# A change to a kernel

A Trainium2 kernel in raw Bass. Each change is traced through the code before it is run; then its result is given, and at the end why.

## The inputs

From the reference program:

~~~python
kernel_name = 'mk_adj_seq_d1_adj_512_87d4fe'
~~~

The reference program's inputs, by name, type and shape:

~~~text
x: float32 [8192, 512]
adj: int32 [8192, 8192]
L0_gnn_W: float32 [512, 64]
L0_gnn_a: float32 [128, 1]
L0_gnn_fc_w: float32 [512, 64]
L0_gnn_fc_b: float32 [512]
L0_gnn_ln1_g: float32 [512]
L0_gnn_ln1_b: float32 [512]
L0_gnn_ln2_g: float32 [512]
L0_gnn_ln2_b: float32 [512]
L0_gnn_fc1_w: float32 [1024, 512]
L0_gnn_fc1_b: float32 [1024]
L0_gnn_fc2_w: float32 [512, 1024]
L0_gnn_fc2_b: float32 [512]
~~~

## The kernel

This version passes the check below. Parts that the changes do not touch are left out, as marked.

~~~python
from contextlib import ExitStack
import numpy as np
import concourse.bass as bass
from concourse import mybir
ALU = mybir.AluOpType
ACT = mybir.ActivationFunctionType
AX_X = mybir.AxisListType.X
RMAX = bass.bass_isa.ReduceOp.max
F32 = mybir.dt.float32
F32R = mybir.dt.float32r
BF16 = mybir.dt.bfloat16
I32 = mybir.dt.int32
P = 128
N = 8192
D = 512
F = D // 8
HID = 2 * D
SLOPE = 0.2
EPS = 1e-5
KT = D // P
HT = HID // P
NT = N // P
BLK = 512
NB = N // BLK
TB = BLK // P
PAIR = 2
NQ = NT // PAIR
RA = 4
RM = 2
RX = 4
SUB = 256
NS = BLK // SUB
TS = SUB // P
GROUP_CHAIN = 2
EPI_CHAIN = 6
MLP_CHAIN = 2
FC1_AT = (0, 0, 1, 2, 4, 6, 7, 9)
GELU_AT = (0, 1, 3, 6, 6, 9, 10, 11)
SPLIT_AT = (2, 4, 4, 7, 10, 11, 12, 13)
FC2_AT = (3, 6, 7, 9, 11, 11, 13, 14)
FC_AT = (5, 8)
X2_AT = (6, 9)
XN_AT = (6, 12)
XT_AT = (9, 12)
HI_AT = (10, 14)
LO_AT = (11, 15)
Y_AT = 15
STORE_AT = 5
LOAD_AT = 6
BIAS_AT = 6
HALF = NQ // NS
BIAS_MM_AT = 5
FC1_PREP_AT = 7
STAGE2_AT = 15
FC2_PREP_AT = 16
ROWS_AT = 24
BIAS3_AT = 26
def gat_layer(nc, x, adj_tiles, w, a, fc_wt, fc_b, ln1_g, ln1_b, ln2_g, ln2_b,
              fc1_wt, fc1_b, fc2_wt, fc2_b, ident_in, out):
    ctx = ExitStack()
    with ctx:
        def sb(name, shape, dt):
            return ctx.enter_context(nc.sbuf_tensor(name, shape, dt))
        def bank(name):
            return ctx.enter_context(nc.psum_tensor(name, [P, 512], F32))
        def sem(name):
            return ctx.enter_context(nc.semaphore(name))
        def early(names, shape):
            with ExitStack() as own:
                return [own.enter_context(nc.sbuf_tensor(name, shape, F32))[:, :, :] for name in names]
        xin = early([f"xin{i}" for i in range(RX)], [P, TB, D])
        wpos = sb("wpos", [P, NT, 2 * F], F32R)
        wneg = sb("wneg", [P, NT, 2 * F], F32R)
        full = early(["full_pos", "full_neg"], [P, NT, F])
# ... lines 75 to 85 left out
        ident = sb("ident", [P, P], F32)
        ones = sb("ones", [P, P], F32)
        negd = sb("negd", [P, NT], F32)
        den_pos = sb("den_pos", [P, NT, 3], BF16)
        den_neg = sb("den_neg", [P, NT, 3], BF16)
        mean_wh = sb("mean_wh", [P, 1], F32)
# ... lines 92 to 98 left out
        KIB = 256
        arena = sb("arena", [P, 46 * KIB], F32)
        def part(start, kib):
            return arena[:, start * KIB:(start + kib) * KIB]
# ... lines 103 to 105 left out
        ht = part(16, 8).rearrange("p (k n) -> p k n", k=KT)
        wht = part(24, 2)
        wh_all = part(26, 16).rearrange("p (t f) -> p t f", t=NT)
        sact = part(16, 2)[0:NT, 0:3 * P].rearrange("p (c n) -> p c n", c=3)
        adj_ring = part(0, 16).bitcast(I32).rearrange("p (r n) -> p r n", r=RA)
        sign_ring = part(16, 4).bitcast(BF16).rearrange("p (r n) -> p r n", r=RM)
        s_bc = part(20, 4).rearrange("p (r n) -> p r n", r=2)
# ... lines 113 to 123 left out
        small = part(42, 4)
        wsb = small[:, 0:KT * F].rearrange("p (k f) -> p k f", k=KT)
        a2 = sb("a2", [F, 2], F32)
        g1 = sb("g1", [P, KT], F32)
        b1 = sb("b1", [P, KT], F32)
        g2 = sb("g2", [P, KT], F32)
        b2 = sb("b2", [P, KT], F32)
        fc1b = sb("fc1b", [P, HT], F32)
        small = small[:, KT * F:].rearrange("p (a n) -> p a n", n=NT)
        sd = small[:, 0:2, :]
        sac = small[:, 2:5, :]
        cols = small[:, 5:9, :]
        bd = small[:, 9:11, :]
        dmax = sb("dmax", [P, 2], F32)
        warm = sb("warm", [P, 2], F32)
        no_nb = sb("no_nb", [P, TB], F32)
        den1 = sb("den1", [P, TB], F32)
        rden = sb("rden", [P, TB], F32)
        sac_dram = nc.dram_tensor("sac_dram", (3, N), F32, kind="Internal").ap()
        banks = [bank(f"bank{i}") for i in range(8)]
        ps_t = banks[0:4]
        ps_wht = banks[4:6]
        ps_whj, ps_misc = banks[6:8]
        ps_sd = ps_whj[:, TB * F:]
        ps_pos, ps_neg, ps_den, ps_x = banks[0:4]
        ps_f = banks[4:6]
        ps_y = banks[6:8]
        consts_in = sem("consts_in")
# ... lines 152 to 155 left out
        hi_copied = sem("hi_copied")
        full_made = sem("full_made")
# ... lines 158 to 162 left out
        xin_in = [sem(f"xin_in{i}") for i in range(RX)]
        xin_free = sem("xin_free")
# ... lines 165 to 168 left out
        xt1 = sem("xt1")
        h1 = sem("h1")
        wht_ps = sem("wht_ps")
        wht_sb = sem("wht_sb")
        whj_ps = sem("whj_ps")
        whj_sb = sem("whj_sb")
        dmax_part = sem("dmax_part")
        dmax_all = sem("dmax_all")
        cols_set = sem("cols_set")
        exps_set = sem("exps_set")
        sact_ps = sem("sact_ps")
        sact_sb = sem("sact_sb")
        sac_out = sem("sac_out")
        mean_ps = sem("mean_ps")
        split_chain = sem("split_chain")
        phase1_done = sem("phase1_done")
        adj_in = [sem(f"adj_in{i}") for i in range(RA)]
        adj_free = sem("adj_free")
        s_in = [sem("s_in0"), sem("s_in1")]
        s_free = sem("s_free")
        ac_in = sem("ac_in")
        ac_free = sem("ac_free")
        sign_made = sem("sign_made")
        signed = sem("signed")
# ... lines 193 to 226 left out
        CONSTS = 10
        def has_store(ib, half):
            return not isinstance(ib, int) or 0 <= 2 * ib - 4 + half < 2 * NB - 2
# ... lines 230 to 236 left out
            emit(NB + 1, 1, False, ((True, False), (False, False)))
        @block.sync
        def _(sp):
            for dst, src in ((ident[:, :], ident_in),
                             (wsb, w.rearrange("(k p) n -> p k n", p=P)),
                             (a2[:, :], a),
                             (g1[:, :], ln1_g), (b1[:, :], ln1_b), (g2[:, :], ln2_g), (b2[:, :], ln2_b),
                             (fc1b[:, :], fc1_b),
                             (fcw2[0:F, :], fc_wt), (fcw2[F:P, :], fc_wt)):
                sp.dma_start(dst, src).then_inc(consts_in, 16)
            xg = x.rearrange("(g t p) n -> g p t n", t=TB, p=P)
            with sp.Fori(0, NB // RX) as gi:
                for par in range(RX):
                    g = gi * RX + par
                    sp.wait_ge(xin_free, g + 1)
                    sp.dma_start(xin[par], xg[bass.ds(g, 1)].rearrange("g p t n -> (g p) t n")
                                 ).then_inc(xin_in[par], 16)
            def load_adj(ib, q):
                sp.wait_ge(adj_free, ib * NQ + (q + 1))
                sp.dma_start(adj_ring[:, q % RA, :],
                             adj_tiles[bass.ds(ib, 1), q].rearrange("b p n -> (b p) n")
                             ).then_inc(adj_in[q % RA], 16)
            for q in range(RA):
                load_adj(0, q)
            sp.wait_ge(sact_sb, 3)
            for c in range(3):
                sp.dma_start(sac_dram[c].rearrange("(t p) -> t p", p=P), sact[:, c, :]).then_inc(sac_out, 16)
            sp.wait_ge(sac_out, 48)
            sp.dma_start(s_bc[:, 0, :], sac_dram[0:1, 0:BLK].broadcast_to([P, BLK])).then_inc(s_in[0], 16)
            xs = x.rearrange("(n t p) d -> n p t d", t=TS, p=P)
            os_ = out.rearrange("(n t p) d -> n p t d", t=TS, p=P)
            def block_sp(ib, par, attn, steps):
                first = isinstance(ib, int) and ib == 0
                for q in range(NQ):
                    half, c = divmod(q, HALF)
                    back, front = steps[half]
                    n = 2 * ib - 3 + half
                    if attn and not (first and q < RA):
                        load_adj(ib, q)
                    if first and q == RA:
                        sp.wait_ge(phase1_done, 1)
                        sp.dma_start(stage1, fc1_wt.rearrange("(k p) n -> p k n", p=P)).then_inc(stage1_in, 16)
                    if first and q == STAGE2_AT:
                        sp.wait_ge(stage1_read, 1)
                        sp.dma_start(stage2, fc2_wt.rearrange("(k p) n -> p k n", p=P)).then_inc(stage2_in, 16)
                    if first and q == ROWS_AT:
                        sp.wait_ge(stage2_read, 1)
                        sp.dma_start(fcb_bc, fc_b.broadcast_to([P, D])).then_inc(rows_in, 16)
                        sp.dma_start(xn[0:3, :], fc2_b.broadcast_to([3, D])).then_inc(rows_in, 16)
                    if attn and q == 3 * HALF // 4:
                        sp.wait_ge(ac_free, ib + 1)
                        for k, dst in ((1, a_bc), (2, c_bc)):
                            sp.dma_start(dst, sac_dram[k:k + 1, bass.ds(ib * BLK, BLK)]
                                         .broadcast_to([P, BLK])).then_inc(ac_in, 16)
                        sp.wait_ge(s_free, ib + 1)
                        nxt = (ib + 1) % NB
# ... lines 293 to 314 left out
        def _(pool):
            pool.memset(warm[:, :], 0.0).then_inc(consts_set, 1)
            pool.memset(ones[:, :], 1.0).then_inc(consts_set, 1)
            pool.memset(minus_half[:, :], -0.5).then_inc(consts_set, 1)
            pool.wait_ge(consts_set, 4)
            with pool.Fori(0, NB // 2) as gi:
                for par in range(2):
                    pool.wait_ge(var1, gi * 2 + (par + 1))
                    pool.tensor_tensor(rstd_2[:, par, :], var_eps[:, :], minus_half[:, :], ALU.pow
                                       ).then_inc(rstd1, 1)
            pool.wait_ge(dmax_part, 1)
            pool.partition_all_reduce(dmax[:, 1:2], dmax[:, 0:1], P, RMAX).then_inc(dmax_all, 1)
            pool.wait_ge(phase1_done, 1)
            def block_pool(ib, par, attn, steps):
                for half in range(NS):
                    back, front = steps[half]
                    n = 2 * ib - 3 + half
                    odd = half % 2
                    for c in range(HALF):
                        if front and c == BIAS_AT:
                            if isinstance(ib, int) and ib == 1:
                                pool.wait_ge(rows_in, 32)
                            pool.wait_ge(x_in[odd], ib * 16)
                            for t in range(TS):
                                pool.tensor_tensor(x2[odd][:, t, :], x2[odd][:, t, :], fcb_bc, ALU.add
                                                   ).then_inc(xb_made, 1)
                        for t in range(TS):
                            if front and c == X2_AT[t]:
                                pool.wait_ge(var2, n * TS + (TS + t + 1))
                                pool.tensor_tensor(rstd[:, t:t + 1], var_eps[:, t:t + 1],
                                                   minus_half[:, t:t + 1], ALU.pow).then_inc(rstd2, 1)
                        for h in range(HT):
                            if back and c == SPLIT_AT[h]:
                                pool.wait_ge(mhi_made, n * HT + (h + 1))
                                pool.tensor_tensor(m_lo[:, h % 2, :], gl[:, h % 2, :],
                                                   m_hi[:, h % 2, :].bitcast(F32), ALU.subtract
                                                   ).then_inc(m_made, 1)
            blocks(pool, block_pool)
        @block.scalar
        def _(act):
            act.sem_inc(masks, 2 * RM)
            act.sem_inc(whj_sb, 2)
            act.sem_inc(gelu_made, 2)
            act.wait_ge(consts_in, 16 * CONSTS)
            act.wait_ge(consts_set, 4)
            with act.Fori(0, NB // 2) as gi:
                for par in range(2):
                    g = gi * 2 + par
                    for k in range(KT):
                        act.wait_ge(xt1, g * KT + (k + 1))
                        act.activation(ht[:, k, :], ps_t[k][:, :], ACT.Identity, bias=b1[:, k:k + 1],
                                       scale=g1[:, k:k + 1]).then_inc(h1, 1)
                    act.wait_ge(wht_ps, g + 1)
                    act.wait_ge(whj_ps, g + 1)
                    act.copy(wht[0:F, :], ps_wht[par][0:F, :]).then_inc(wht_sb, 1)
                    act.wait_ge(whj_ps, g + 2)
                    act.copy(wh_all[:, bass.ds(g * TB, TB), :],
                             ps_whj[:, 0:TB * F].rearrange("p (t f) -> p t f", t=TB)).then_inc(whj_sb, 1)
                    act.copy(sd[:, :, bass.ds(g * TB, TB)],
                             ps_sd[:, 0:2 * TB].rearrange("p (t c) -> p c t", c=2)).then_inc(whj_sb, 1)
            act.wait_ge(cols_set, 4)
            act.activation(bd[:, 0, :], cols[:, 0, :], ACT.Exp).then_inc(exps_set, 1)
            act.activation(bd[:, 1, :], cols[:, 0, :], ACT.Exp, scale=SLOPE).then_inc(exps_set, 1)
            act.activation(sac[:, 1, :], cols[:, 2, :], ACT.Exp, scale=1 - SLOPE).then_inc(exps_set, 1)
            act.activation(sac[:, 2, :], cols[:, 3, :], ACT.Exp, scale=SLOPE - 1).then_inc(exps_set, 1)
            act.copy(sac[:, 0, :], sd[:, 0, :]).then_inc(exps_set, 1)
            act.wait_ge(full_made, 1)
            act.copy(wpos[:, :, 0:F], full[0]).then_inc(hi_copied, 1)
            act.wait_ge(sact_ps, 1)
            for c in range(3):
                act.copy(sact[:, c, :], ps_misc[0:NT, c * P:(c + 1) * P]).then_inc(sact_sb, 1)
            act.wait_ge(full_made, 2)
            act.copy(wneg[:, :, 0:F], full[1]).then_inc(hi_copied, 1)
            act.wait_ge(phase1_done, 1)
            def block_act(ib, par, attn, steps):
                act.activation(warm[:, 1:2], warm[:, 0:1], ACT.Gelu)
                for q in range(NQ):
                    half, c = divmod(q, HALF)
                    back, front = steps[half]
                    n = 2 * ib - 3 + half
                    if attn:
                        act.wait_ge(signed, ib * NQ + (q + 1))
                        act.wait_ge(masks_free, ib * NQ + (q + 1))
                        src = sign_ring[:, q % RM, :]
                        act.activation(mpos[:, q % RM, :], src, ACT.Relu, scale=2.0).then_inc(masks, 1)
                        act.activation(mneg[:, q % RM, :], src, ACT.Relu, scale=-2.0).then_inc(masks, 1)
                    for h in range(HT):
                        if back and c == GELU_AT[h]:
                            act.wait_ge(f_ps, n * HT + (h + 2))
                            act.wait_ge(m_made, n * HT + (h + 1))
                            act.activation(gl[:, h % 2, :], ps_f[h % 2][:, 0:SUB], ACT.Gelu,
                                           bias=fc1_bias[:, h:h + 1]).then_inc(gelu_made, 1)
                    for t in range(TS):
                        if front and c == HI_AT[t]:
                            act.wait_ge(xt2, n * TS + (TS + t + 2))
                            if t == 0:
                                act.wait_ge(f_ps, n * HT + (HT + 1))
                            act.copy(h2_hi[:, :, t * P:(t + 1) * P],
                                     ps_x[:, :].rearrange("p (k n) -> p k n", k=KT)).then_inc(h2hi_made, 1)
            blocks(act, block_act)
        @block.vector
        def _(dve):
            dve.memset(mean_wh[:, :], 0.0).then_inc(consts_set, 1)
            dve.sem_inc(xin_free, RX)
            dve.sem_inc(adj_free, RA)
            dve.sem_inc(ac_free, 1)
            dve.sem_inc(s_free, 1)
            dve.sem_inc(m_made, 2)
# ... lines 423 to 450 left out
            dve.wait_ge(whj_sb, 2 * NB + 2)
            dve.tensor_reduce(dmax[:, 0:1], sd[:, 1, :], AX_X, ALU.max).then_inc(dmax_part, 1)
            dve.tensor_scalar(negd[:, :], sd[:, 1, :], -1.0, None, ALU.mult).then_inc(split_chain, 1)
            dve.wait_ge(dmax_all, 1)
            dve.tensor_scalar(cols[:, 0, :], sd[:, 1, :], dmax[:, 1:2], None, ALU.subtract).then_inc(cols_set, 1)
            dve.tensor_scalar(cols[:, 1, :], sd[:, 0, :], dmax[:, 1:2], None, ALU.add).then_inc(cols_set, 1)
            dve.tensor_scalar(cols[:, 2, :], sd[:, 0, :], dmax[:, 1:2], 0.0, ALU.add, ALU.min).then_inc(cols_set, 1)
            dve.tensor_scalar(cols[:, 3, :], sd[:, 0, :], dmax[:, 1:2], 0.0, ALU.add, ALU.max).then_inc(cols_set, 1)
            dve.wait_ge(exps_set, 2)
            for c in range(2):
                dve.tensor_tensor(full[c], wh_all, bd[:, c, :].unsqueeze(2).broadcast_to([P, NT, F]), ALU.mult
                                  ).then_inc(full_made, 1)
            dve.wait_ge(exps_set, 5)
            step = 1
            for c, wdst, ddst in ((0, wpos, den_pos), (1, wneg, den_neg)):
                fac, rest = bd[:, c, :], cols[:, c, :]
                dve.tensor_copy(ddst[:, :, 0], fac).then_inc(split_chain, 1)
                step += 1
                dve.wait_ge(split_chain, step)
                dve.tensor_tensor(rest, fac, ddst[:, :, 0], ALU.subtract).then_inc(split_chain, 1)
                step += 1
                dve.wait_ge(split_chain, step)
                dve.tensor_copy(ddst[:, :, 1], rest).then_inc(split_chain, 1)
                step += 1
                dve.wait_ge(split_chain, step)
                dve.tensor_tensor(ddst[:, :, 2], rest, ddst[:, :, 1], ALU.subtract).then_inc(split_chain, 1)
                dve.wait_ge(hi_copied, c + 1)
                dve.tensor_tensor(wdst[:, :, F:2 * F], full[c], wdst[:, :, 0:F].bitcast(F32), ALU.subtract
                                  ).then_inc(split_chain, 1)
                step += 2
            dve.wait_ge(mean_ps, 1)
            dve.tensor_scalar(mean_wh[0:F, :], ps_wht[0][0:F, 0:1], 1.0 / N, None, ALU.mult).then_inc(split_chain, 1)
            dve.memset(ps_den[:, :], 0.0).then_inc(split_chain, 1)
            dve.wait_ge(split_chain, step + 2)
            dve.wait_ge(sac_out, 48)
            dve.sem_inc(phase1_done, 1)
            def prepare(q):
                if q == FC1_PREP_AT:
                    dve.wait_ge(bias_mm, 1)
                    dve.tensor_tensor(fc1_bias[:, :], ps_y[0][:, 0:HT], fc1b[:, :], ALU.add).then_inc(prep_chain, 1)
                    for k in range(KT):
                        dve.tensor_scalar(stage1[:, k, :], stage1[:, k, :], g2[:, k:k + 1], None, ALU.mult
                                          ).then_inc(prep_chain, 1)
                if q == FC1_PREP_AT + 2:
                    dve.wait_ge(prep_chain, 5)
                    dve.tensor_copy(fc1_hi[:, :, :], stage1).then_inc(prep_chain, 1)
                if q == FC1_PREP_AT + 4:
                    dve.wait_ge(prep_chain, 6)
                    dve.tensor_tensor(fc1_lo[:, :, :], stage1, fc1_hi[:, :, :].bitcast(F32), ALU.subtract
                                      ).then_inc(stage1_read, 1)
                if q == FC2_PREP_AT:
                    dve.wait_ge(stage2_in, 16)
                    dve.tensor_copy(fc2_hi[:, :, :], stage2).then_inc(prep_chain, 1)
                if q == FC2_PREP_AT + 2:
                    dve.wait_ge(prep_chain, 7)
                    dve.tensor_tensor(fc2_lo[:, :, :], stage2, fc2_hi[:, :, :].bitcast(F32), ALU.subtract
                                      ).then_inc(stage2_read, 1)
                if q == BIAS3_AT:
                    dve.wait_ge(rows_in, 32)
                    dve.memset(ones3, 1.0).then_inc(bias_chain, 1)
                    for p3 in range(3):
                        dve.tensor_copy(tail3, xn[0:3, :]).then_inc(bias_chain, 1)
                        dve.wait_ge(bias_chain, 1 + 3 * p3 + 1)
                        if p3 == 0:
                            dve.tensor_scalar(bias3[0:3, :], tail3, ident[0:3, 0:1], None, ALU.mult
                                              ).then_inc(bias_chain, 1)
                        else:
                            dve.scalar_tensor_tensor(out=bias3[0:3, :], in0=tail3, scalar=ident[0:3, p3:p3 + 1],
                                                     in1=bias3[0:3, :], op0=ALU.mult, op1=ALU.add
                                                     ).then_inc(bias_chain, 1)
                        dve.tensor_tensor(xn[0:3, :], xn[0:3, :], tail3, ALU.subtract).then_inc(bias_chain, 1)
                        dve.wait_ge(bias_chain, 1 + 3 * p3 + 3)
                    dve.sem_inc(bias3_made, 1)
            def s_loads(ib, par):
                if isinstance(ib, int):
                    return (ib // 2 + 1) * 16
                return (ib - par) * 8 + 16
            def sign(ib, par, q):
                dve.wait_ge(masks, ib * (2 * NQ) + (2 * q + 2))
                for u in range(PAIR):
                    j = PAIR * q + u
                    ins = dve.tensor_scalar(sign_ring[:, q % RM, u * BLK:(u + 1) * BLK], s_bc[:, par, :],
                                            negd[:, j:j + 1], 0.5, ALU.is_ge, ALU.subtract)
                ins.then_inc(sign_made, 1)
                if q == NQ - 1:
                    dve.wait_ge(sign_made, ib * NQ + NQ)
                    dve.sem_inc(s_free, 1)
            def mask_sign(ib, q):
# ... lines 539 to 541 left out
                dve.scalar_tensor_tensor(out=sign_ring[:, q % RM, :], in0=adj_ring[:, q % RA, :], scalar=0.0,
                                         in1=sign_ring[:, q % RM, :], op0=ALU.is_gt, op1=ALU.mult
                                         ).then_inc(signed, 1)
                dve.wait_ge(signed, k + 1)
                dve.sem_inc(adj_free, 1)
            def epilogue(ib, q):
                e = ib * EPI_CHAIN
                if q == 0:
                    dve.wait_ge(attn_ps, ib + 1)
                    dve.wait_ge(ac_in, ib * 32 + 32)
                    dve.wait_ge(comb_free, ib + 1)
                    dve.tensor_tensor(comb, a_bc, ps_pos[:, :], ALU.mult).then_inc(epi_chain, 1)
                    dve.tensor_tensor(tmp, c_bc, ps_neg[:, :], ALU.mult).then_inc(epi_chain, 1)
                    dve.wait_ge(epi_chain, e + 1)
                    h = P // 2
                    dve.tensor_tensor(a_bc[0:h, :], a_bc[0:h, :], ps_den[0:h, :], ALU.mult).then_inc(den_parts, 1)
                    dve.tensor_tensor(a_bc[h:P, :], c_bc[h:P, :], ps_den[h:P, :], ALU.mult).then_inc(den_parts, 1)
                if q == 1:
                    dve.wait_ge(den_parts, ib * 2 + 2)
                    dve.sem_inc(attn_ps_free, 1)
                    dve.wait_ge(epi_chain, e + 2)
                    dve.tensor_tensor(comb, comb, tmp, ALU.add).then_inc(epi_chain, 1)
                if q == 3:
                    dve.wait_ge(den_col, ib + 1)
                    dve.tensor_scalar(no_nb[:, :], ps_x[:, 0:TB], 0.0, None, ALU.is_equal).then_inc(epi_chain, 1)
                    dve.wait_ge(epi_chain, e + 4)
                    dve.tensor_tensor(den1[:, :], no_nb[:, :], ps_x[:, 0:TB], ALU.add).then_inc(epi_chain, 1)
                    dve.wait_ge(epi_chain, e + 5)
                    dve.sem_inc(den_col_read, 1)
                    dve.reciprocal(rden[:, :], den1[:, :]).then_inc(epi_chain, 1)
                if q == 5:
                    dve.wait_ge(den_sum, ib + 1)
                    dve.tensor_scalar(c_bc, ps_x[:, :], 0.0, None, ALU.is_equal).then_inc(den_read, 1)
                    dve.wait_ge(den_read, ib + 1)
                    dve.wait_ge(epi_chain, e + 6)
                    dve.scalar_tensor_tensor(out=comb, in0=c_bc, scalar=mean_wh[:, 0:1], in1=comb,
                                             op0=ALU.mult, op1=ALU.add).then_inc(comb_made, 1)
                    dve.wait_ge(comb_made, ib + 1)
                    dve.sem_inc(ac_free, 1)
# ... lines 581 to 604 left out
            def gelu_high(n, h):
                dve.wait_ge(gelu_made, n * HT + (h + 3))
                dve.wait_ge(m_free, n * HT + (h + 1))
                dve.tensor_copy(m_hi[:, h % 2, :], gl[:, h % 2, :]).then_inc(mhi_made, 1)
# ... lines 609 to 613 left out
            def block_dve(ib, par, attn, steps):
# ... lines 615 to 617 left out
                for q in range(NQ):
# ... lines 619 to 623 left out
                        if q + 1 < NQ:
                            sign(ib, par, q + 1)
                    if isinstance(ib, int) and ib == 0:
                        prepare(q)
                    if steps[0][1]:
                        epilogue(ib - 1, q)
                    for h in range(HT):
# ... lines 631 to 643 left out
        def _(pe):
# ... lines 645 to 652 left out
            def transpose_group(g, par, k):
                if k == 0:
                    pe.wait_ge(xn1, g + 1)
                for t in range(TB):
                    ins = pe.transpose(ps_t[k][:, t * P:(t + 1) * P], xin[par][:, t, k * P:(k + 1) * P],
                                       ident[:, :])
                ins.then_inc(xt1, 1)
                if k == KT - 1:
                    pe.wait_ge(xt1, g * KT + KT)
                    pe.sem_inc(xin_free, 1)
            def project(g, par, nxt):
                pe.wait_ge(wht_sb, g + 1)
                for k in range(KT):
                    pe.wait_ge(h1, g * KT + (k + 1))
                    ins = pe.matmul(ps_wht[par % 2][0:F, :], wsb[:, k, :], ht[:, k, :],
                                    start=(k == 0), stop=(k == KT - 1))
                    if k == KT - 1:
                        ins.then_inc(wht_ps, 1)
                    if nxt:
                        transpose_group(g + 1, (par + 1) % RX, k)
                pe.wait_ge(wht_sb, g + 3)
                pe.wait_ge(whj_sb, g * 2 + 2)
                for t in range(TB):
                    pe.matmul(ps_sd[:, 2 * t:2 * t + 2], wht[0:F, t * P:(t + 1) * P], a2[:, :],
                              start=True, stop=True)
                    ins = pe.transpose(ps_whj[:, t * F:(t + 1) * F], wht[0:F, t * P:(t + 1) * P],
                                       ident[0:F, 0:F])
                ins.then_inc(whj_ps, 1)
            for k in range(KT):
                transpose_group(0, 0, k)
            with pe.Fori(0, NB // RX - 1) as gi:
                for par in range(RX):
                    project(gi * RX + par, par, True)
            for par in range(RX):
                project(NB - RX + par, par, par < RX - 1)
            pe.wait_ge(exps_set, 5)
            for c in range(3):
                ins = pe.transpose(ps_misc[0:NT, c * P:(c + 1) * P], sac[:, c, :], ident[:, :])
            ins.then_inc(sact_ps, 1)
            pe.wait_ge(consts_set, 4)
            for t in range(NT):
                ins = pe.matmul(ps_wht[0][0:F, 0:1], wh_all[:, t, :], ones[:, 0:1], start=(t == 0), stop=(t == NT - 1))
            ins.then_inc(mean_ps, 1)
            def attention(ib, q):
                pe.wait_ge(masks, ib * (2 * NQ) + (2 * q + 6))
                if q == 0:
                    pe.wait_ge(attn_ps_free, ib + 1)
                r = q % RM
                for u in range(PAIR):
                    j = PAIR * q + u
                    cut = slice(u * BLK, (u + 1) * BLK)
                    pe.matmul(ps_pos[:, :], wpos[:, j, :], mpos[:, r, cut], start=(j == 0), stop=(j == NT - 1))
                    pe.matmul(ps_neg[:, :], wneg[:, j, :], mneg[:, r, cut], start=(j == 0), stop=(j == NT - 1))
                for c, (m, dw) in enumerate(((mpos, den_pos), (mneg, den_neg))):
                    for u in range(PAIR):
                        j = PAIR * q + u
                        o = 32 * (2 * c + u)
                        half = m[:, r, u * BLK:(u + 1) * BLK].bitcast(BF16)[:, 1::2]
                        ins = pe.matmul(ps_den[o:o + 3, :], dw[:, j, :], half, start=(q == 0), stop=(q == NQ - 1),
                                        tile_position=(0, o))
                ins.then_inc(masks_free, 1)
                if q == NQ - 1:
                    pe.wait_ge(masks_free, ib * NQ + (NQ + RM))
                    pe.sem_inc(attn_ps, 1)
# ... lines 717 to 769 left out
                if h == HT - 1:
                    pe.wait_ge(m_free, n * HT + (HT + 2))
                    pe.sem_inc(y_ps, 1)
            pe.wait_ge(phase1_done, 1)
            def block_pe(ib, par, attn, steps):
                for q in range(NQ):
                    half, c = divmod(q, HALF)
                    back, front = steps[half]
                    n = 2 * ib - 3 + half
                    for h in range(HT):
                        if back and c == FC2_AT[h]:
                            fc2(ib, n, h)
                        if back and c == FC1_AT[h]:
                            fc1(n, h)
                    if isinstance(ib, int) and ib == 0 and q == BIAS_MM_AT:
                        pe.wait_ge(stage1_in, 16)
                        for h in range(HT):
                            for k in range(KT):
                                ins = pe.matmul(ps_y[0][:, h:h + 1], stage1[:, k, h * P:(h + 1) * P],
                                                b2[:, k:k + 1], start=(k == 0), stop=(k == KT - 1))
                        ins.then_inc(bias_mm, 1)
                    if steps[0][1]:
                        denominators(ib - 1, q)
                    for t in range(TS):
                        if front and c == XT_AT[t]:
                            transpose_rows(n + 1, t)
                        if front and c == FC_AT[t]:
                            fc(ib - 1, n + 1, half, t)
                    if attn:
                        attention(ib, q)
            blocks(pe, block_pe)
def kernel(**inputs):
# ... lines 802 to 806 left out
    def columns(v):
        return v.reshape(-1, P).T
# ... lines 809 to 818 left out
    aps = {k: nc.dram_tensor("in_" + k, v.shape, mybir.dt.from_np(v.dtype), kind="ExternalInput").ap()
           for k, v in arrays.items()}
    out = nc.dram_tensor("out", (N, D), F32, kind="ExternalOutput").ap()
# ... lines 822 to 825 left out
~~~

## The check

Each version is built for the chip and then run in the instruction-level simulator with its race detector on. The run must end, and the outputs must be finite and agree with the reference within bounds. A version can fail by a data race, a semaphore race, a deadlock, NaN or inf, wrong values, a read of memory that it has not written, or a refusal by the build. The simulator fills memory that was never written with NaN and refuses most reads of bytes that still belong to an earlier tile.

## Change 1, to the kernel above

~~~diff
--- before.py
+++ after.py
@@ -49,12 +49,15 @@
 LOAD_AT = 6
 BIAS_AT = 6
 HALF = NQ // NS
-BIAS_MM_AT = 5
-FC1_PREP_AT = 7
-STAGE2_AT = 15
-FC2_PREP_AT = 16
-ROWS_AT = 24
-BIAS3_AT = 26
+WT = NT // 4
+WEIGHTS_AT = (0, 1, 3, 5)
+STAGE1_AT = 10
+BIAS_MM_AT = 11
+FC1_PREP_AT = 12
+STAGE2_AT = 20
+FC2_PREP_AT = 21
+ROWS_AT = 27
+BIAS3_AT = 29
 def gat_layer(nc, x, adj_tiles, w, a, fc_wt, fc_b, ln1_g, ln1_b, ln2_g, ln2_b,
               fc1_wt, fc1_b, fc2_wt, fc2_b, ident_in, out):
     ctx = ExitStack()
@@ -106,7 +109,7 @@
         ht = part(16, 8).rearrange("p (k n) -> p k n", k=KT)
         wht = part(24, 2)
         wh_all = part(26, 16).rearrange("p (t f) -> p t f", t=NT)
-        sact = part(16, 2)[0:NT, 0:3 * P].rearrange("p (c n) -> p c n", c=3)
+        sact = part(24, 2)[0:NT, 0:3 * P].rearrange("p (c n) -> p c n", c=3)
         adj_ring = part(0, 16).bitcast(I32).rearrange("p (r n) -> p r n", r=RA)
         sign_ring = part(16, 4).bitcast(BF16).rearrange("p (r n) -> p r n", r=RM)
         s_bc = part(20, 4).rearrange("p (r n) -> p r n", r=2)
@@ -131,10 +134,10 @@
         fc1b = sb("fc1b", [P, HT], F32)
         small = small[:, KT * F:].rearrange("p (a n) -> p a n", n=NT)
         sd = small[:, 0:2, :]
-        sac = small[:, 2:5, :]
+        ac = small[:, 2:4, :]
         cols = small[:, 5:9, :]
         bd = small[:, 9:11, :]
-        dmax = sb("dmax", [P, 2], F32)
+        dmax = sb("dmax", [P, 3], F32)
         warm = sb("warm", [P, 2], F32)
         no_nb = sb("no_nb", [P, TB], F32)
         den1 = sb("den1", [P, TB], F32)
@@ -145,6 +148,7 @@
         ps_wht = banks[4:6]
         ps_whj, ps_misc = banks[6:8]
         ps_sd = ps_whj[:, TB * F:]
+        ps_dt, ps_dmax, _, ps_s = ps_t
         ps_pos, ps_neg, ps_den, ps_x = banks[0:4]
         ps_f = banks[4:6]
         ps_y = banks[6:8]
@@ -173,17 +177,21 @@
         whj_ps = sem("whj_ps")
         whj_sb = sem("whj_sb")
         dmax_part = sem("dmax_part")
+        dmax_row = sem("dmax_row")
+        dmax_one = sem("dmax_one")
+        dmax_ps = sem("dmax_ps")
         dmax_all = sem("dmax_all")
         cols_set = sem("cols_set")
         exps_set = sem("exps_set")
-        sact_ps = sem("sact_ps")
+        s_ps = sem("s_ps")
+        ac_ps = sem("ac_ps")
         sact_sb = sem("sact_sb")
         sac_out = sem("sac_out")
         mean_ps = sem("mean_ps")
         split_chain = sem("split_chain")
-        phase1_done = sem("phase1_done")
+        low_made = sem("low_made")
+        weights_made = sem("weights_made")
         adj_in = [sem(f"adj_in{i}") for i in range(RA)]
-        adj_free = sem("adj_free")
         s_in = [sem("s_in0"), sem("s_in1")]
         s_free = sem("s_free")
         ac_in = sem("ac_in")
@@ -237,6 +245,8 @@
             emit(NB + 1, 1, False, ((True, False), (False, False)))
         @block.sync
         def _(sp):
+            xg = x.rearrange("(g t p) n -> g p t n", t=TB, p=P)
+            sp.dma_start(xin[0], xg[0]).then_inc(xin_in[0], 16)
             for dst, src in ((ident[:, :], ident_in),
                              (wsb, w.rearrange("(k p) n -> p k n", p=P)),
                              (a2[:, :], a),
@@ -244,25 +254,28 @@
                              (fc1b[:, :], fc1_b),
                              (fcw2[0:F, :], fc_wt), (fcw2[F:P, :], fc_wt)):
                 sp.dma_start(dst, src).then_inc(consts_in, 16)
-            xg = x.rearrange("(g t p) n -> g p t n", t=TB, p=P)
-            with sp.Fori(0, NB // RX) as gi:
+            for g in range(1, RX):
+                sp.dma_start(xin[g], xg[g]).then_inc(xin_in[g], 16)
+            with sp.Fori(1, NB // RX) as gi:
                 for par in range(RX):
                     g = gi * RX + par
-                    sp.wait_ge(xin_free, g + 1)
+                    sp.wait_ge(xin_free, g + (1 - RX))
                     sp.dma_start(xin[par], xg[bass.ds(g, 1)].rearrange("g p t n -> (g p) t n")
                                  ).then_inc(xin_in[par], 16)
             def load_adj(ib, q):
-                sp.wait_ge(adj_free, ib * NQ + (q + 1))
+                sp.wait_ge(signed, ib * NQ + (q + 1))
                 sp.dma_start(adj_ring[:, q % RA, :],
                              adj_tiles[bass.ds(ib, 1), q].rearrange("b p n -> (b p) n")
                              ).then_inc(adj_in[q % RA], 16)
             for q in range(RA):
                 load_adj(0, q)
+            sp.wait_ge(sact_sb, 1)
+            sp.dma_start(sac_dram[0].rearrange("(t p) -> t p", p=P), sact[:, 0, :]).then_inc(sac_out, 16)
+            sp.wait_ge(sac_out, 16)
+            sp.dma_start(s_bc[:, 0, :], sac_dram[0:1, 0:BLK].broadcast_to([P, BLK])).then_inc(s_in[0], 16)
             sp.wait_ge(sact_sb, 3)
-            for c in range(3):
+            for c in range(1, 3):
                 sp.dma_start(sac_dram[c].rearrange("(t p) -> t p", p=P), sact[:, c, :]).then_inc(sac_out, 16)
-            sp.wait_ge(sac_out, 48)
-            sp.dma_start(s_bc[:, 0, :], sac_dram[0:1, 0:BLK].broadcast_to([P, BLK])).then_inc(s_in[0], 16)
             xs = x.rearrange("(n t p) d -> n p t d", t=TS, p=P)
             os_ = out.rearrange("(n t p) d -> n p t d", t=TS, p=P)
             def block_sp(ib, par, attn, steps):
@@ -273,8 +286,9 @@
                     n = 2 * ib - 3 + half
                     if attn and not (first and q < RA):
                         load_adj(ib, q)
-                    if first and q == RA:
-                        sp.wait_ge(phase1_done, 1)
+                    if first and q == STAGE1_AT:
+                        sp.wait_ge(weights_made, NT // WT)
+                        sp.wait_ge(mean_ps, 1)
                         sp.dma_start(stage1, fc1_wt.rearrange("(k p) n -> p k n", p=P)).then_inc(stage1_in, 16)
                     if first and q == STAGE2_AT:
                         sp.wait_ge(stage1_read, 1)
@@ -284,6 +298,8 @@
                         sp.dma_start(fcb_bc, fc_b.broadcast_to([P, D])).then_inc(rows_in, 16)
                         sp.dma_start(xn[0:3, :], fc2_b.broadcast_to([3, D])).then_inc(rows_in, 16)
                     if attn and q == 3 * HALF // 4:
+                        if first:
+                            sp.wait_ge(sac_out, 48)
                         sp.wait_ge(ac_free, ib + 1)
                         for k, dst in ((1, a_bc), (2, c_bc)):
                             sp.dma_start(dst, sac_dram[k:k + 1, bass.ds(ib * BLK, BLK)]
@@ -322,9 +338,14 @@
                     pool.wait_ge(var1, gi * 2 + (par + 1))
                     pool.tensor_tensor(rstd_2[:, par, :], var_eps[:, :], minus_half[:, :], ALU.pow
                                        ).then_inc(rstd1, 1)
-            pool.wait_ge(dmax_part, 1)
-            pool.partition_all_reduce(dmax[:, 1:2], dmax[:, 0:1], P, RMAX).then_inc(dmax_all, 1)
-            pool.wait_ge(phase1_done, 1)
+            pool.wait_ge(whj_sb, 2 * NB + 2)
+            pool.wait_ge(exps_set, 2)
+            for p in range(NT // WT):
+                for c in range(2):
+                    tiles = slice(p * WT, (p + 1) * WT)
+                    pool.tensor_tensor(full[c][:, tiles, :], wh_all[:, tiles, :],
+                                       bd[:, c, tiles].unsqueeze(2).broadcast_to([P, WT, F]), ALU.mult
+                                       ).then_inc(full_made, 1)
             def block_pool(ib, par, attn, steps):
                 for half in range(NS):
                     back, front = steps[half]
@@ -357,43 +378,52 @@
             act.sem_inc(gelu_made, 2)
             act.wait_ge(consts_in, 16 * CONSTS)
             act.wait_ge(consts_set, 4)
-            with act.Fori(0, NB // 2) as gi:
+            def nodes_first(g):
+                act.wait_ge(whj_ps, g + 2)
+                act.copy(wh_all[:, bass.ds(g * TB, TB), :],
+                         ps_whj[:, 0:TB * F].rearrange("p (t f) -> p t f", t=TB)).then_inc(whj_sb, 1)
+                act.copy(sd[:, :, bass.ds(g * TB, TB)],
+                         ps_sd[:, 0:2 * TB].rearrange("p (t c) -> p c t", c=2)).then_inc(whj_sb, 1)
+            def project_act(g, par):
+                for k in range(KT):
+                    act.wait_ge(xt1, g * KT + (k + 1))
+                    act.activation(ht[:, k, :], ps_t[k][:, :], ACT.Identity, bias=b1[:, k:k + 1],
+                                   scale=g1[:, k:k + 1]).then_inc(h1, 1)
+                    if k == 2 and not (isinstance(g, int) and g == 0):
+                        nodes_first(g - 1)
+                act.wait_ge(wht_ps, g + 1)
+                act.copy(wht[0:F, :], ps_wht[par][0:F, :]).then_inc(wht_sb, 1)
+            for g in range(2):
+                project_act(g, g)
+            with act.Fori(1, NB // 2) as gi:
                 for par in range(2):
-                    g = gi * 2 + par
-                    for k in range(KT):
-                        act.wait_ge(xt1, g * KT + (k + 1))
-                        act.activation(ht[:, k, :], ps_t[k][:, :], ACT.Identity, bias=b1[:, k:k + 1],
-                                       scale=g1[:, k:k + 1]).then_inc(h1, 1)
-                    act.wait_ge(wht_ps, g + 1)
-                    act.wait_ge(whj_ps, g + 1)
-                    act.copy(wht[0:F, :], ps_wht[par][0:F, :]).then_inc(wht_sb, 1)
-                    act.wait_ge(whj_ps, g + 2)
-                    act.copy(wh_all[:, bass.ds(g * TB, TB), :],
-                             ps_whj[:, 0:TB * F].rearrange("p (t f) -> p t f", t=TB)).then_inc(whj_sb, 1)
-                    act.copy(sd[:, :, bass.ds(g * TB, TB)],
-                             ps_sd[:, 0:2 * TB].rearrange("p (t c) -> p c t", c=2)).then_inc(whj_sb, 1)
-            act.wait_ge(cols_set, 4)
+                    project_act(gi * 2 + par, par)
+            nodes_first(NB - 1)
+            act.wait_ge(s_ps, 1)
+            act.copy(sact[:, 0, :], ps_s[0:NT, 0:P]).then_inc(sact_sb, 1)
+            act.wait_ge(cols_set, 3)
             act.activation(bd[:, 0, :], cols[:, 0, :], ACT.Exp).then_inc(exps_set, 1)
             act.activation(bd[:, 1, :], cols[:, 0, :], ACT.Exp, scale=SLOPE).then_inc(exps_set, 1)
-            act.activation(sac[:, 1, :], cols[:, 2, :], ACT.Exp, scale=1 - SLOPE).then_inc(exps_set, 1)
-            act.activation(sac[:, 2, :], cols[:, 3, :], ACT.Exp, scale=SLOPE - 1).then_inc(exps_set, 1)
-            act.copy(sac[:, 0, :], sd[:, 0, :]).then_inc(exps_set, 1)
-            act.wait_ge(full_made, 1)
-            act.copy(wpos[:, :, 0:F], full[0]).then_inc(hi_copied, 1)
-            act.wait_ge(sact_ps, 1)
-            for c in range(3):
-                act.copy(sact[:, c, :], ps_misc[0:NT, c * P:(c + 1) * P]).then_inc(sact_sb, 1)
-            act.wait_ge(full_made, 2)
-            act.copy(wneg[:, :, 0:F], full[1]).then_inc(hi_copied, 1)
-            act.wait_ge(phase1_done, 1)
+            act.activation(ac[:, 0, :], cols[:, 1, :], ACT.Exp, scale=1 - SLOPE).then_inc(exps_set, 1)
+            act.activation(ac[:, 1, :], cols[:, 2, :], ACT.Exp, scale=SLOPE - 1).then_inc(exps_set, 1)
+            act.wait_ge(ac_ps, 1)
+            for c in range(2):
+                act.copy(sact[:, 1 + c, :], ps_misc[0:NT, c * P:(c + 1) * P]).then_inc(sact_sb, 1)
+            def high_weights(p):
+                tiles = slice(p * WT, (p + 1) * WT)
+                for c, wdst in enumerate((wpos, wneg)):
+                    act.wait_ge(full_made, 2 * p + c + 1)
+                    act.copy(wdst[:, tiles, 0:F], full[c][:, tiles, :]).then_inc(hi_copied, 1)
             def block_act(ib, par, attn, steps):
                 act.activation(warm[:, 1:2], warm[:, 0:1], ACT.Gelu)
                 for q in range(NQ):
                     half, c = divmod(q, HALF)
                     back, front = steps[half]
                     n = 2 * ib - 3 + half
+                    if isinstance(ib, int) and ib == 0 and q in WEIGHTS_AT:
+                        high_weights(WEIGHTS_AT.index(q))
                     if attn:
-                        act.wait_ge(signed, ib * NQ + (q + 1))
+                        act.wait_ge(signed, ib * NQ + (q + (RA + 1)))
                         act.wait_ge(masks_free, ib * NQ + (q + 1))
                         src = sign_ring[:, q % RM, :]
                         act.activation(mpos[:, q % RM, :], src, ACT.Relu, scale=2.0).then_inc(masks, 1)
@@ -416,7 +446,7 @@
         def _(dve):
             dve.memset(mean_wh[:, :], 0.0).then_inc(consts_set, 1)
             dve.sem_inc(xin_free, RX)
-            dve.sem_inc(adj_free, RA)
+            dve.sem_inc(signed, RA)
             dve.sem_inc(ac_free, 1)
             dve.sem_inc(s_free, 1)
             dve.sem_inc(m_made, 2)
@@ -451,39 +481,42 @@
             dve.wait_ge(whj_sb, 2 * NB + 2)
             dve.tensor_reduce(dmax[:, 0:1], sd[:, 1, :], AX_X, ALU.max).then_inc(dmax_part, 1)
             dve.tensor_scalar(negd[:, :], sd[:, 1, :], -1.0, None, ALU.mult).then_inc(split_chain, 1)
+            dve.memset(ps_den[:, :], 0.0).then_inc(split_chain, 1)
+            dve.wait_ge(dmax_row, 1)
+            dve.tensor_reduce(dmax[0:1, 1:2], ps_dt[0:1, 0:P], AX_X, ALU.max).then_inc(dmax_one, 1)
+            dve.wait_ge(dmax_ps, 1)
+            dve.tensor_copy(dmax[:, 2:3], ps_dmax[:, 0:1]).then_inc(dmax_all, 1)
             dve.wait_ge(dmax_all, 1)
-            dve.tensor_scalar(cols[:, 0, :], sd[:, 1, :], dmax[:, 1:2], None, ALU.subtract).then_inc(cols_set, 1)
-            dve.tensor_scalar(cols[:, 1, :], sd[:, 0, :], dmax[:, 1:2], None, ALU.add).then_inc(cols_set, 1)
-            dve.tensor_scalar(cols[:, 2, :], sd[:, 0, :], dmax[:, 1:2], 0.0, ALU.add, ALU.min).then_inc(cols_set, 1)
-            dve.tensor_scalar(cols[:, 3, :], sd[:, 0, :], dmax[:, 1:2], 0.0, ALU.add, ALU.max).then_inc(cols_set, 1)
-            dve.wait_ge(exps_set, 2)
-            for c in range(2):
-                dve.tensor_tensor(full[c], wh_all, bd[:, c, :].unsqueeze(2).broadcast_to([P, NT, F]), ALU.mult
-                                  ).then_inc(full_made, 1)
-            dve.wait_ge(exps_set, 5)
-            step = 1
-            for c, wdst, ddst in ((0, wpos, den_pos), (1, wneg, den_neg)):
-                fac, rest = bd[:, c, :], cols[:, c, :]
-                dve.tensor_copy(ddst[:, :, 0], fac).then_inc(split_chain, 1)
-                step += 1
+            dve.tensor_scalar(cols[:, 0, :], sd[:, 1, :], dmax[:, 2:3], None, ALU.subtract).then_inc(cols_set, 1)
+            dve.tensor_scalar(cols[:, 1, :], sd[:, 0, :], dmax[:, 2:3], 0.0, ALU.add, ALU.min).then_inc(cols_set, 1)
+            dve.tensor_scalar(cols[:, 2, :], sd[:, 0, :], dmax[:, 2:3], 0.0, ALU.add, ALU.max).then_inc(cols_set, 1)
+            dve.wait_ge(exps_set, 4)
+            step = 2
+            for i in range(3):
+                for c, ddst in enumerate((den_pos, den_neg)):
+                    src = bd[:, c, :] if i == 0 else cols[:, c, :]
+                    dve.tensor_copy(ddst[:, :, i], src).then_inc(split_chain, 1)
+                step += 2
                 dve.wait_ge(split_chain, step)
-                dve.tensor_tensor(rest, fac, ddst[:, :, 0], ALU.subtract).then_inc(split_chain, 1)
-                step += 1
-                dve.wait_ge(split_chain, step)
-                dve.tensor_copy(ddst[:, :, 1], rest).then_inc(split_chain, 1)
-                step += 1
-                dve.wait_ge(split_chain, step)
-                dve.tensor_tensor(ddst[:, :, 2], rest, ddst[:, :, 1], ALU.subtract).then_inc(split_chain, 1)
-                dve.wait_ge(hi_copied, c + 1)
-                dve.tensor_tensor(wdst[:, :, F:2 * F], full[c], wdst[:, :, 0:F].bitcast(F32), ALU.subtract
-                                  ).then_inc(split_chain, 1)
-                step += 2
-            dve.wait_ge(mean_ps, 1)
-            dve.tensor_scalar(mean_wh[0:F, :], ps_wht[0][0:F, 0:1], 1.0 / N, None, ALU.mult).then_inc(split_chain, 1)
-            dve.memset(ps_den[:, :], 0.0).then_inc(split_chain, 1)
-            dve.wait_ge(split_chain, step + 2)
-            dve.wait_ge(sac_out, 48)
-            dve.sem_inc(phase1_done, 1)
+                if i < 2:
+                    for c, ddst in enumerate((den_pos, den_neg)):
+                        src = bd[:, c, :] if i == 0 else cols[:, c, :]
+                        dve.tensor_tensor(cols[:, c, :], src, ddst[:, :, i], ALU.subtract).then_inc(split_chain, 1)
+                    step += 2
+                    dve.wait_ge(split_chain, step)
+            def low_weights(p):
+                tiles = slice(p * WT, (p + 1) * WT)
+                for c, wdst in enumerate((wpos, wneg)):
+                    dve.wait_ge(hi_copied, 2 * p + c + 1)
+                    dve.tensor_tensor(wdst[:, tiles, F:2 * F], full[c][:, tiles, :],
+                                      wdst[:, tiles, 0:F].bitcast(F32), ALU.subtract).then_inc(low_made, 1)
+                dve.wait_ge(low_made, 2 * p + 2)
+                dve.sem_inc(weights_made, 1)
+                if p == NT // WT - 1:
+                    dve.wait_ge(mean_ps, 1)
+                    dve.tensor_scalar(mean_wh[0:F, :], ps_wht[0][0:F, 0:1], 1.0 / N, None, ALU.mult
+                                      ).then_inc(split_chain, 1)
+                    dve.wait_ge(split_chain, step + 1)
             def prepare(q):
                 if q == FC1_PREP_AT:
                     dve.wait_ge(bias_mm, 1)
@@ -542,8 +575,6 @@
                 dve.scalar_tensor_tensor(out=sign_ring[:, q % RM, :], in0=adj_ring[:, q % RA, :], scalar=0.0,
                                          in1=sign_ring[:, q % RM, :], op0=ALU.is_gt, op1=ALU.mult
                                          ).then_inc(signed, 1)
-                dve.wait_ge(signed, k + 1)
-                dve.sem_inc(adj_free, 1)
             def epilogue(ib, q):
                 e = ib * EPI_CHAIN
                 if q == 0:
@@ -624,6 +655,8 @@
                         if q + 1 < NQ:
                             sign(ib, par, q + 1)
                     if isinstance(ib, int) and ib == 0:
+                        if q in WEIGHTS_AT:
+                            low_weights(WEIGHTS_AT.index(q))
                         prepare(q)
                     if steps[0][1]:
                         epilogue(ib - 1, q)
@@ -660,16 +693,7 @@
                 if k == KT - 1:
                     pe.wait_ge(xt1, g * KT + KT)
                     pe.sem_inc(xin_free, 1)
-            def project(g, par, nxt):
-                pe.wait_ge(wht_sb, g + 1)
-                for k in range(KT):
-                    pe.wait_ge(h1, g * KT + (k + 1))
-                    ins = pe.matmul(ps_wht[par % 2][0:F, :], wsb[:, k, :], ht[:, k, :],
-                                    start=(k == 0), stop=(k == KT - 1))
-                    if k == KT - 1:
-                        ins.then_inc(wht_ps, 1)
-                    if nxt:
-                        transpose_group(g + 1, (par + 1) % RX, k)
+            def nodes_first(g):
                 pe.wait_ge(wht_sb, g + 3)
                 pe.wait_ge(whj_sb, g * 2 + 2)
                 for t in range(TB):
@@ -678,23 +702,46 @@
                     ins = pe.transpose(ps_whj[:, t * F:(t + 1) * F], wht[0:F, t * P:(t + 1) * P],
                                        ident[0:F, 0:F])
                 ins.then_inc(whj_ps, 1)
+            def project(g, par):
+                pe.wait_ge(wht_sb, g + 1)
+                for k in range(KT):
+                    pe.wait_ge(h1, g * KT + (k + 1))
+                    ins = pe.matmul(ps_wht[par % 2][0:F, :], wsb[:, k, :], ht[:, k, :],
+                                    start=(k == 0), stop=(k == KT - 1))
+                    if k == KT - 1:
+                        ins.then_inc(wht_ps, 1)
+                    if not (isinstance(g, int) and g == NB - 1):
+                        transpose_group(g + 1, (par + 1) % RX, k)
+                    if k == 1 and not (isinstance(g, int) and g == 0):
+                        nodes_first(g - 1)
             for k in range(KT):
                 transpose_group(0, 0, k)
-            with pe.Fori(0, NB // RX - 1) as gi:
+            for g in range(RX):
+                project(g, g)
+            with pe.Fori(1, NB // RX - 1) as gi:
                 for par in range(RX):
-                    project(gi * RX + par, par, True)
-            for par in range(RX):
-                project(NB - RX + par, par, par < RX - 1)
-            pe.wait_ge(exps_set, 5)
-            for c in range(3):
-                ins = pe.transpose(ps_misc[0:NT, c * P:(c + 1) * P], sac[:, c, :], ident[:, :])
-            ins.then_inc(sact_ps, 1)
+                    project(gi * RX + par, par)
+            for g in range(NB - RX, NB):
+                project(g, g % RX)
+            nodes_first(NB - 1)
+            pe.wait_ge(whj_sb, 2 * NB + 2)
+            pe.transpose(ps_s[0:NT, 0:P], sd[:, 0, :], ident[:, :]).then_inc(s_ps, 1)
+            pe.wait_ge(dmax_part, 1)
+            pe.transpose(ps_dt[0:1, 0:P], dmax[:, 0:1], ident[:, :]).then_inc(dmax_row, 1)
             pe.wait_ge(consts_set, 4)
+            pe.wait_ge(dmax_one, 1)
+            pe.matmul(ps_dmax[:, 0:1], ones[0:1, :], dmax[0:1, 1:2], start=True, stop=True).then_inc(dmax_ps, 1)
             for t in range(NT):
                 ins = pe.matmul(ps_wht[0][0:F, 0:1], wh_all[:, t, :], ones[:, 0:1], start=(t == 0), stop=(t == NT - 1))
             ins.then_inc(mean_ps, 1)
+            pe.wait_ge(exps_set, 4)
+            for c in range(2):
+                ins = pe.transpose(ps_misc[0:NT, c * P:(c + 1) * P], ac[:, c, :], ident[:, :])
+            ins.then_inc(ac_ps, 1)
             def attention(ib, q):
                 pe.wait_ge(masks, ib * (2 * NQ) + (2 * q + 6))
+                if isinstance(ib, int) and ib == 0 and q % (WT // PAIR) == 0:
+                    pe.wait_ge(weights_made, q // (WT // PAIR) + 1)
                 if q == 0:
                     pe.wait_ge(attn_ps_free, ib + 1)
                 r = q % RM
@@ -770,7 +817,6 @@
                 if h == HT - 1:
                     pe.wait_ge(m_free, n * HT + (HT + 2))
                     pe.sem_inc(y_ps, 1)
-            pe.wait_ge(phase1_done, 1)
             def block_pe(ib, par, attn, steps):
                 for q in range(NQ):
                     half, c = divmod(q, HALF)
~~~

### Trace

1. Hunks in order.
 - Constants: `WT = NT // 4` = 16, `WEIGHTS_AT`, `STAGE1_AT = 10`; later prepare slots.
 - `sact` moves from `part(16, 2)` to `part(24, 2)`.
 - `sac` (3 rows) becomes `ac` (2 rows); `dmax` grows to 3 columns.
 - `ps_dt, ps_dmax, _, ps_s = ps_t`: banks 0, 1, 3.
 - New semaphores for the max chain, `low_made`, `weights_made`; `adj_free` and `phase1_done` go.
 - SP: xin loads 0 to 3 lose their wait, the loop starts at 1, and its wait is `g + (1 - RX)`; `load_adj` waits on `signed`; sac stores are split; stage1 moves to q = 10.
 - Pool: the all-reduce goes; the `full` products come in 8 pieces.
 - ACT: `nodes_first` is delayed one group; `high_weights` runs inside block 0.
 - DVE: `signed` starts at RA; new max chain; interleaved split; `low_weights`.
 - PE: delayed `nodes_first`, max transpose and broadcast, per-quarter `weights_made` waits.

2. xin loads. Old: `sp.wait_ge(xin_free, g + 1)` for g from 0. New: `sp.dma_start(xin[0], xg[0])`, then 1 to 3 with no wait, then for gi = 1..3 `sp.wait_ge(xin_free, g + (1 - RX))`. Who increments `xin_free`? PE, once per group: `pe.wait_ge(xt1, g * KT + KT)` then `pe.sem_inc(xin_free, 1)`. Also DVE at its start: `dve.sem_inc(xin_free, RX)`, which the diff keeps as a context line beside the replaced `adj_free` line. So the value is 4 plus the groups that PE has transposed.

3. Trips of that loop, with the credit of 4.
 - g = 4, slot `xin[0]`: wait for 4 + (1 - 4) = 1. The credit gives 4, with no group finished. Reuse of slot 0 needs group 0 transposed, which is value 5. The old wait was 5.
 - g = 7, slot 3: wait for 4, again met by the credit alone; group 3 would need 8.
 - g = 8, slot 0: wait for 5, met after group 0; group 4, the prior occupant, needs value 9.
 - g = 15, slot 3: wait for 12, met after 8 groups; group 11, the prior occupant, needs 16.
 The wait value was shifted as if the semaphore started at 0, while the initial increment stayed. Every reuse is released up to four groups too early.

4. Does something else hold the g = 4 load back? Before it SP only issues: xin 0, ten constants, xin 1 to 3. None of these is followed by an SP wait. `xin_in[0]` is not waited on by SP. The DVE credit sits near the head of its queue, after one memset. The Trainium skill (DMA page) states that two DMAs through the same engine or queue are not ordered; only a wait on the completion semaphore orders them. So load 4 writes `xin[0]` while load 0 may still be writing it, and while group 0 is not yet normalised or transposed. The PE read `pe.transpose(..., xin[par][:, t, k * P:(k + 1) * P], ident)` for group 0 has no wait chain that precedes load 4. The normalising lines are partly left out, but they cannot hold SP, whose only wait here is the printed one. This is an unordered write against write, and write against read, on `xin[0..3]`.

5. A companion effect: loads 0 and 4 both add 16 to `xin_in[0]` in flight together. The same DMA page warns that two DMAs in flight sharing a semaphore can satisfy a wait before the first has landed. The DVE wait on `xin_in` is among lines left out, so its exact value is not shown. This gives a semaphore-race reading of the same fault, second to the memory conflict.

6. `signed` as a replacement for `adj_free`. Starts at 4; `load_adj(ib, q)` waits for `ib * NQ + (q + 1)`. q = 0..3 need 1..4: met by the credit. q = 4 needs 5, mask 0 complete, the reader of ring slot 0. ACT waits `q + (RA + 1)`: q = 0 needs 5, one mask. Here the credit was carried into the other waiter, which makes the contrast with step 3 clear. Closed.

7. Max chain. `dmax[:, 0:1]` written, `dmax_part`; PE transposes to `ps_dt[0:1, 0:P]`; DVE reduces to `dmax[0:1, 1:2]`; PE multiplies `ones[0:1, :]` by that, K = 1, out [128, 1] in bank 1; DVE copies to `dmax[:, 2:3]` and waits `dmax_all`. Only partition 0 of column 1 is written, and only it is read. `ones` is covered by `consts_set` 4. Legal operands: PE reads SBUF and writes PSUM, DVE reads PSUM. Closed by the waits on `dmax_row`, `dmax_one`, `dmax_ps`.

8. Bank 2 memset and bank 3 transposes: do they meet ACT's reads of `ps_t`? Both engines wait `whj_sb` for 2 * 16 + 2 = 34, reached only after ACT's last `nodes_first`, itself behind `whj_ps` 17, which PE raises after waiting `wht_sb` and `h1`. Closed. Bank 6 and 7 uses follow `ac_ps` and `stage1_in`.

9. `split_chain`: negd 1, memset 2, so `step = 2`. Copies 4, subtracts 6, copies 8, subtracts 10, copies 12, each waited on. The mean scaling gives 13 = `step + 1`. Closed. `exps_set` 4 precedes the overwriting of `cols`, so ACT's reads of it are over.

10. `sact` on `wht`'s bytes: ACT's first copy follows `s_ps`, and PE has finished its last `wht` reads before `whj_ps` 17, which ACT awaited. Closed. The stage1 load waits `weights_made` 4 and `mean_ps`, covering `wh_all` readers wherever that staging lies.

11. Cycle check for the weights: `high_weights(0)` at q = 0 needs `full_made` 1 and 2 from Pool, which needs only `exps_set` 2; `low_weights(0)` needs `hi_copied` 2; PE then gets `weights_made` 1. ACT's `high_weights(1)` at q = 1 needs `full_made` 4. No mutual wait appears in the printed lines.

12. The delayed `nodes_first`. PE's project(1) at k = 1 issues nodes_first(0), which waits `wht_sb` 3, and the first ACT copy of `wht` follows `wht_ps` 1. Presuming `wht_sb` starts at a credit of 2 (that line is left out), this is met. ACT at k = 2 then awaits `whj_ps` 2, and PE has waited only for h1 of k = 0 and 1 by then. No cycle is visible.

13. Weighing. The newer chains mostly close. The xin ring does not: with the kept credit, load g = 4 is released at value 4 against a wait of 1, on every schedule, with group 0 still in use. The shared `xin_in` count is a second face of the same fault, and wrong values would follow behind it. With the race detector on, the forecast is a data race on the `xin` slots, met at the start of phase 1.

Verdict before the run: it fails with a data race (chance of passing: 4 in 100).

### Result

The version failed with a data race.

~~~text
RaceCondition: Single-core race (core 0)
WRITE(xin0) without proper synchronization with prior op READ(xin0) which is DVE instruction #2, but this WRITE is only synchronized with DVE instructions through #0. The current op is SDMA packets on HWDGE queue of SP (qSPDynamicHW) engines 0,1,2,3,4,5,6,7,8,9,10,11,12,13,14,15 (#14 on engine 0).
Prior Instruction I-2490 : DVE BNStats wait:S[xin_in0]>=R[DVE_tmp_2487] out=[dt.float32@stats_2_set:[[48, 128], [1, 6]]] in=[dt.float32@xin0_set:[[2048, 128], [1, 512]]] 
Current Instruction I-80 :  SP DMACopy out=[dt.float32@xin0_set:[[2048, 128], [512, 4], [1, 512]], R64[SP_bcreg0_lo:SP_bcreg0_hi]] in=[dt.float32@in_x_set:R[SP_tmp_78][[512, 128], [65536, 4], [1, 512]], R64[SP_bcreg0_lo:SP_bcreg0_hi]] queue=qSPDynamicHW mode=Copy oob_is_err=True cce_op=AluOpType.bypass single_packet=False ant_dge_precooked=True  update:S[xin_in0]+=16
~~~

## Trying a fix

Step 3 found it: the kept credit of 4 already satisfies `g + (1 - RX)` for g = 4 to 7. SP's load I-80 writes `xin0` while DVE's BNStats I-2490 still reads group 0; the write is ordered only behind DVE #0. The count must include the credit.

~~~diff
--- before.py
+++ after.py
@@ -260,5 +260,5 @@
                 for par in range(RX):
                     g = gi * RX + par
-                    sp.wait_ge(xin_free, g + (1 - RX))
+                    sp.wait_ge(xin_free, g + 1)
                     sp.dma_start(xin[par], xg[bass.ds(g, 1)].rearrange("g p t n -> (g p) t n")
                                  ).then_inc(xin_in[par], 16)
~~~

Load 4 now waits for 5, the credit plus the transposes of group 0, and load 15 for 16. Those transposes follow `xn1`, so the reads and the earlier load are over. The final value of 20 leaves no wait unmet. The first four loads stay unguarded on fresh slots. Staging buffers in left-out lines and the removed `phase1_done` could hide a second fault, but the printed chains close. Chance of passing: 86 in 100.

The patched version passed the check.

The run confirms the restored count in the simulator; the patched version was not run on a chip. The patch cures the fault, because each reuse again waits for its slot's prior group. It keeps the first four loads free of waits, as the change wrote them. Deleting `dve.sem_inc(xin_free, RX)` instead, with the wait left at `g + (1 - RX)`, would give the same counts. The forecast's claim about `xn1` rests on left-out lines. No hunk was tested alone.

## Why change 1 failed

The rule that decides the case is in the code: a wait for reuse must reach the initial credit plus the groups that have to be finished. Before the change, `sp.wait_ge(xin_free, g + 1)` did so, and the credit served the first four loads.

A chip could be harmed (not run): no wait holds the write back. The DMA page of the Trainium skill also warns that two DMAs in flight on one semaphore can fill its count before the first has landed; in the failed version loads 0 and 4 share `xin_in[0]` in that way.

The trace in hindsight. Steps 2 and 3 decided it, and their counts hold. Step 4 named the PE transpose and load 0 as rivals; the message names the DVE `BNStats` read, whose line is left out, though the step did cover normalising.

Step 11 is false in "which needs only `exps_set` 2": Pool also runs `pool.wait_ge(whj_sb, 2 * NB + 2)`, which is 34, and the `var1` loop before it. No cycle follows from that.

Step 5's second face rested on a left-out wait; in the patched version load 4 waits until group 0 is transposed, so the passing run shows no such fault. Step 12 presumed a `wht_sb` credit from a left-out line. The passing run settles, for the simulator, the doubts of steps 6 to 12.

To carry over. When a ring's first loads are issued without waits and the remaining wait values are lowered by the ring size, check that the semaphore's initial credit is removed as well, by computing the wait of the first reuse against credit plus finished groups.
